# A change to a kernel

A Trainium2 kernel in raw Bass. Each change is traced through the code before it is run; then its result is given, and at the end why.

## The inputs

From the reference program:

~~~python
kernel_name = 'mk_adj_ffn_d1_adj_r2_e5c3f9'
_drawn_inputs = setup_inputs
def setup_inputs(seed: int=0):
    np.random.seed(seed)
    _w = jnp.asarray
    def _rec_inputs():
        import jax
        import jax.numpy as jnp
        _gk = jax.random.key(seed)
        x = -0.0002928 + 1 * jax.random.normal(jax.random.fold_in(_gk, 1), (2048, 512), jnp.float32)
        _w = (1.0 + jnp.arange(2048, dtype=jnp.float32)) ** (-0.5)
        _w = _w / _w.mean()
        _pij = jnp.clip(0.0078125 * _w[:, None] * _w[None, :], 0.0, 1.0)
        _a = jax.random.uniform(jax.random.fold_in(_gk, 2), (2048, 2048)) < _pij
        _af = _a.astype(jnp.float32)
        adj = _af
        return (x, adj)
    x, adj = _rec_inputs()
    def _L0_gnn_setup():
        import jax, jax.numpy as jnp
        import numpy as np
        N = 2048
        D_IN = 512
        H = 16
        DH = D_IN // H
        ALPHA = 0.2
        MASK_VAL = -65500.0
        key = jax.random.key(seed)
        ks = jax.random.split(key, 7)
        x = jax.random.normal(ks[0], (N, D_IN), dtype=jnp.float32)
        adj = jax.random.randint(ks[1], (N, N), 0, 2).astype(jnp.float32)
        s = 1.0 / np.sqrt(D_IN)
        W_seq = jax.random.normal(ks[2], (D_IN, D_IN), dtype=jnp.float32) * s
        a1 = jax.random.normal(ks[3], (DH,), dtype=jnp.float32) / np.sqrt(DH)
        a2 = jax.random.normal(ks[4], (DH,), dtype=jnp.float32) / np.sqrt(DH)
        W_out = jax.random.normal(ks[5], (D_IN, D_IN), dtype=jnp.float32) * s
        b_out = jax.random.normal(ks[6], (D_IN,), dtype=jnp.float32) * 0.01
        return {'x': x, 'adj': adj, 'W_seq': W_seq, 'a1': a1, 'a2': a2, 'W_out': W_out, 'b_out': b_out}
    _L0_gnn_all = _L0_gnn_setup()
    _L0_gnn_in = {k: v for k, v in _L0_gnn_all.items() if k in ('W_seq', 'a1', 'a2', 'W_out', 'b_out')}
    del _L0_gnn_all
    def _L0_ffn_setup():
        import jax, jax.numpy as jnp
        import numpy as np
        NUM_EXPERTS = 8
        CAPACITY_FACTOR = 1.0
        key = jax.random.key(seed)
        k1, k2, k3, k4 = jax.random.split(key, 4)
        B, S, D, E, F = (8, 1024, 512, NUM_EXPERTS, 2048)
        x = jax.random.normal(k1, (B, S, D), dtype=jnp.float32)
        router_w = jax.random.normal(k2, (D, E), dtype=jnp.float32) * D ** (-0.5)
        w1 = jax.random.normal(k3, (E, D, F), dtype=jnp.float32) * D ** (-0.5)
        w2 = jax.random.normal(k4, (E, F, D), dtype=jnp.float32) * F ** (-0.5)
        return {'x': x, 'router_w': router_w, 'w1': w1, 'w2': w2}
    _L0_ffn_all = _L0_ffn_setup()
    _L0_ffn_in = {k: v for k, v in _L0_ffn_all.items() if k in ('router_w', 'w1', 'w2')}
    del _L0_ffn_all
    return {'x': x, 'adj': adj, 'L0_gnn_W_seq': _L0_gnn_in['W_seq'], 'L0_gnn_a1': _L0_gnn_in['a1'], 'L0_gnn_a2': _L0_gnn_in['a2'], 'L0_gnn_W_out': _L0_gnn_in['W_out'], 'L0_gnn_b_out': _L0_gnn_in['b_out'], 'L0_ffn_router_w': _L0_ffn_in['router_w'], 'L0_ffn_w1': _L0_ffn_in['w1'], 'L0_ffn_w2': _L0_ffn_in['w2']}
def setup_inputs(seed=0):
    import zlib
    import numpy as np
    out = dict(_drawn_inputs(seed))
    spreads = {}
    factors = {'L0_gnn_b_out': 4.136}
    for name, (base, spread) in spreads.items():
        noise = np.random.default_rng([zlib.crc32(name.encode()), seed]).standard_normal(out[name].shape)
        drawn = base * np.exp(spread * noise) if base else spread * noise
        out[name] = jnp.asarray(drawn.astype(out[name].dtype))
    for name, factor in factors.items():
        out[name] = (out[name] * factor).astype(out[name].dtype)
    return out
~~~

## The kernel

This version passes the check below. Parts that the changes do not touch are left out, as marked.

~~~python
from contextlib import ExitStack
import concourse.bass as bass
from concourse import mybir
ALU = mybir.AluOpType
ACT = mybir.ActivationFunctionType
AX = mybir.AxisListType
F32 = mybir.dt.float32
BF16 = mybir.dt.bfloat16
F16 = mybir.dt.float16
I32 = mybir.dt.int32
U8 = mybir.dt.uint8
F8 = mybir.dt.float8e4
U32 = mybir.dt.uint32
F32R = mybir.dt.float32r
P = 128
EPS = 1e-5
ALPHA = 0.2
LO = 2048.0
SHIFT = 256.0
STEEP = 2.0 ** 100
EDGE = 112.0
OFF = 4096
DVE_TILES = (2, 5, 8, 11, 14)
def live(t, back, tiles):
    return not isinstance(t, int) or 0 <= t - back < tiles
def wait(eng, sem, count):
    if not isinstance(count, int) or count > 0:
        eng.wait_ge(sem, count)
class Steps:
    def __init__(self, eng, sem):
        self.eng, self.sem, self.base, self.n = eng, sem, 0, 0
    def done(self, ins):
        ins.then_inc(self.sem, 1)
        self.n += 1
        self.eng.wait_ge(self.sem, self.base + self.n)
def in_pairs(eng, tiles, first, last, body, steps=None, per=0, by=2):
    for t in range(first):
        body(t, t % by)
    loops = (tiles - first) // by
    if steps:
        start, steps.n, before = steps.base, 0, steps.n
        start = start + before
    with eng.Fori(0, loops) as i:
        for k in range(by):
            if steps:
                steps.base, steps.n = start + i * (by * per) + k * per, 0
            body(i * by + (first + k), k)
            assert not steps or steps.n == per, (steps.n, per)
    if steps:
        steps.base, steps.n = start + loops * by * per, 0
    for t in range(tiles, last):
        body(t, t % by)
def gnn_moe(nc, x, adj, W_seq, a1, a2, W_out, b_out, router_w, w1, w2, out):
    N, D = x.shape
    DH = a1.shape[0]
    H = D // DH
    E, _, F = w1.shape
    C = N // E
    T = N // P
    DK = D // P
    FT = F // P
    CT = C // P
    GP = FT // 2
    WC = 4
    FC = FT // WC
    DC = DH + 1
    VC = 2 * DC
    ROW = D + 4
    ACT_TILES = [j for j in range(T) if j not in DVE_TILES]
    ROW_LOADS = 4
    XB = 4
    NT, NM = 11, 8
    assert len(ACT_TILES) % NT == 0 and T % NM == 0
    s1T_dram = nc.dram_tensor("s1T_dram", (H, N), F32, kind="Internal").ap()
    slots_dram = nc.dram_tensor("slots_dram", (E * C, ROW), F32, kind="Internal").ap()
    with ExitStack() as ctx:
        def sem(name):
            return ctx.enter_context(nc.semaphore(name))
        CONST = 14336
        SIZE = 212608
        arena = ctx.enter_context(nc.sbuf_tensor("arena", [P, SIZE // 4], F32))
        cursor = [0]
        start_of = {}
        def at(offset, name, shape, dt):
            size = {F32: 4, F32R: 4, I32: 4, U32: 4, BF16: 2, F16: 2, U8: 1, F8: 1}[dt]
            n = size
            for s in shape[1:]:
                n *= s
            start_of[name] = offset
            cursor[0] = offset + (n + 31) // 32 * 32
            assert cursor[0] <= SIZE, (name, cursor[0])
            return nc.alloc_sbuf_tensor_at(name, shape, dt, offset=ARENA + offset)
        def after(name, shape, dt):
            return at(cursor[0], name, shape, dt)
        ARENA = 16512
        ident = at(0, "ident", [P, P], F32)
        ident_b = after("ident_b", [P, P], BF16)
        ones = after("ones", [H, P], F32)
        ones_b = after("ones_b", [P, P], BF16)
        earlier_b = after("earlier_b", [P, P], BF16)
        a_bc = after("a_bc", [P, 2, DH], F32)
        scores = after("scores", [P, T, 2 * H], F32)
        uu = after("uu", [P, H, T, 2], F32)
        uuV = after("uuV", [P, H, T, 2], F32)
        AA = after("AA", [P, H, T, 2], F32)
# ... lines 106 to 118 left out
        lonely = after("lonely", [P, 2], F32)
        router_sb = after("router_sb", [P, DK, E], F32)
        rden = after("rden", [P, 2, H], F32)
        logits = after("logits", [P, T, E], F32)
# ... lines 123 to 127 left out
        assert cursor[0] <= CONST, cursor[0]
        wout_sb = at(CONST, "wout_sb", [P, DK, D], F32)
        bout_bc = after("bout_bc", [P, D], F32)
        MAIN = cursor[0]
        adjT = at(MAIN, "adjT", [P, T, N], U8)
        above = [after(f"above{k}", [P, N], U8) for k in range(len(DVE_TILES))]
        relus = [after(f"relu{k}", [P, N], F8) for k in range(NT)]
# ... lines 135 to 137 left out
        both = after("both", [P, T, VC], F32)
        seq = after("seq", [P, T, D], F32)
        a_row = [after(f"a_row{k}", [P, N], F32) for k in range(2)]
        a_row_end = cursor[0]
        masks = [at(SIZE - (NM - k) * N, f"mask{k}", [P, N], U8) for k in range(NM)]
        assert a_row_end <= start_of["mask0"]
        adj_in = [at(start_of["hid"], "adj_in0", [P, N], F32), after("adj_in1", [P, N], F32)]
        adj_b = [after(f"adj_b{k}", [P, N], BF16) for k in range(2)]
        xn = [after(f"xn{k}", [P, D], F32) for k in range(2)]
        assert cursor[0] <= start_of["tables0"]
        slot_init = at(start_of["tables0"], "slot_init", [P, ROW], F32)
        w_times_a = after("w_times_a", [P, 4, DK, D // 2], F32)
        assert cursor[0] <= start_of["seq"]
        wseq_sb = at(start_of["a_row0"], "wseq_sb", [P, DK, D], F32)
        w_score = after("w_score", [P, DK, 2 * H], F32)
        assert cursor[0] <= start_of["mask0"]
        x_in = [at(start_of["mask0"] + k * D * 4, f"x_in{k}", [P, D], F32) for k in range(XB)]
        wseq_hi = at(start_of["above0"], "wseq_hi", [P, DK, D], F32R)
        wseq_lo = after("wseq_lo", [P, DK, D], F32R)
        xnT_hi = [after(f"xnT_hi{k}", [P, DK, P], F32R) for k in range(2)]
        xnT_lo = [after(f"xnT_lo{k}", [P, DK, P], F32R) for k in range(2)]
        w_score_hi = after("w_score_hi", [P, DK, 2 * H], F32R)
        w_score_lo = after("w_score_lo", [P, DK, 2 * H], F32R)
        assert cursor[0] <= start_of["hid"]
        s1T = at(start_of["mask0"], "s1T", [H, N], F32)
        assert cursor[0] + 6 * H * T * 4 <= SIZE
        sumB = [after(f"sumB{k}", [P, H, T], F32) for k in range(6)]
        rows = at(MAIN, "rows", [P, T, ROW], F32)
        heads = [after(f"heads{k}", [P, D], F32) for k in range(2)]
        headsT = [after(f"headsT{k}", [P, DK, P], F32) for k in range(2)]
        z = [after(f"z{k}", [P, D], F32) for k in range(2)]
        xn2 = [after(f"xn2_{k}", [P, D], F32) for k in range(2)]
        xn2T = [after(f"xn2T{k}", [P, DK, P], F32) for k in range(2)]
        assert cursor[0] <= start_of["hid"], (cursor[0], start_of["hid"])
        def parts(offset, name, shape):
            raw = at(offset, f"{name}_raw", shape, F32)
            lo = at(offset, f"{name}_lo", shape, F32R)
            return raw, after(f"{name}_hi", shape, F32R), lo
        W_BASE = SIZE - 2 * WC * 2 * FC * D * 4
        w2_raw, w2_hi, w2_lo = zip(*(parts(W_BASE + c * 2 * FC * D * 4, f"w2_{c}", [P, FC, D]) for c in range(WC)))
        w1_raw, w1_hi, w1_lo = zip(*(parts(W_BASE + (WC + c) * 2 * FC * D * 4, f"w1_{c}", [P, DK, F // WC]) for c in range(WC)))
        xT_hi = [at(CONST, "xT_hi0", [P, DK, C], F32R), after("xT_hi1", [P, DK, C], F32R)]
        xT_lo = [after(f"xT_lo{k}", [P, DK, C], F32R) for k in range(2)]
        h_raw, h_hi, h_lo = parts(cursor[0], "h", [P, FT, C])
        slot_rows = [after("slot_rows0", [P, ROW], F32)]
# ... lines 183 to 185 left out
        assert cursor[0] <= W_BASE, (cursor[0], W_BASE)
        ez = [at(start_of["scores"], "ez0", [P, D], F32), at(start_of["uu"], "ez1", [P, D], F32)]
        rt = [at(start_of["heads0"] + 512 * k, f"rt{k}", [P, T, E], F32) for k in range(8)]
        rt1 = [at(start_of["heads0"] + 4096 + 64 * k, f"rt1_{k}", [P, T], F32) for k in range(6)]
        cum_b = at(start_of["heads0"] + 4608, "cum_b", [P, T, E], BF16)
        oh_b = at(start_of["heads0"] + 4864, "oh_b", [P, T, E], BF16)
        ps = ctx.enter_context(nc.psum_tensor("ps", [P, 8, 512], F32))
        node_ps = ps[:, :, :].rearrange("p b (i c) -> p (b i) c", i=2)
        pool_step, dve_step = sem("pool_step"), sem("dve_step")
        consts = sem("consts")
        wseq_in, a_in, slot_init_out = sem("wseq_in"), sem("a_in"), sem("slot_init_out")
        x_loaded = [sem(f"x_loaded{k}") for k in range(XB)]
        adj_loaded = [sem(f"adj_loaded{k}") for k in range(2)]
        wa_products = sem("wa_products")
        xn_ready, deg_ready, adjb_ready = sem("xn_ready"), sem("deg_ready"), sem("adjb_ready")
        xn_turned, adj_turned0, adj_turned1 = sem("xn_turned"), sem("adj_turned0"), sem("adj_turned1")
        centered, xnT_hi_ready, scores_ready = sem("centered"), sem("xnT_hi_ready"), sem("scores_ready")
        wseq_hi_ready, wseq_ready, w_score_ready = sem("wseq_hi_ready"), sem("wseq_ready"), sem("w_score_ready")
        xnT_ready, adjT_half0, adjT_half1 = sem("xnT_ready"), sem("adjT_half0"), sem("adjT_half1")
        seq_product, seq_ready = sem("seq_product"), sem("seq_ready")
        s1_turned, s1T_ready, s1T_out = sem("s1_turned"), sem("s1T_ready"), sem("s1T_out")
        bmax_ready, bmax_turned = sem("bmax_ready"), sem("bmax_turned")
        bdiag_ready, bmax_spread = sem("bdiag_ready"), sem("bmax_spread")
        var_ready, dev_ready = sem("var_ready"), sem("dev_ready")
        args_ready, exps_ready, factors_ready = sem("args_ready"), sem("exps_ready"), sem("factors_ready")
        a_row_in = [sem(f"a_row_in{k}") for k in range(2)]
        relu_ready, above_ready = sem("relu_ready"), sem("above_ready")
        mask_ready, mask_used = sem("mask_ready"), sem("mask_used")
        value_ready, table_ready = sem("value_ready"), sem("table_ready")
# ... lines 215 to 233 left out
        def wait_apart(eng, sem, count):
            wait(eng, sem, count)
            if not isinstance(count, int):
                eng.sem_inc(waited, 1)
        def times_a(eng, i):
            half = slice(i // 2 * (D // 2), (i // 2 + 1) * (D // 2))
            for d in range(DK):
                ins = eng.tensor_tensor(w_times_a[:, i, d, :].rearrange("p (h c) -> p h c", c=DH),
                                        wseq_sb[:, d, half].rearrange("p (h c) -> p h c", c=DH),
                                        a_bc[:, i % 2, :].unsqueeze(1).broadcast_to([P, H // 2, DH]), ALU.mult)
            return ins
        block = ctx.enter_context(nc.Block())
        @block.sync
        def _(sp):
            sp.dma_start(wseq_sb[:], W_seq.rearrange("(k p) n -> p k n", p=P)).then_inc(wseq_in, 16)
            for i, a in enumerate((a1, a2)):
                sp.dma_start(a_bc[:, i, :], a.rearrange("(o d) -> o d", o=1).broadcast_to([P, DH])).then_inc(a_in, 16)
            sp.dma_start(router_sb[:], router_w.rearrange("(k p) e -> p k e", p=P)).then_inc(a_in, 16)
            def load(t, m):
                k = m % 2
                wait(sp, xn_ready, t - XB + 1)
                sp.dma_start(x_in[m][:], x[bass.ds(t * P, P), :]).then_inc(x_loaded[m], 16)
                wait(sp, deg_ready, t - 1)
                sp.dma_start(adj_in[k][:], adj[bass.ds(t * P, P), :]).then_inc(adj_loaded[k], 16)
            in_pairs(sp, T, XB, T, load, by=XB)
            sp.wait_ge(consts, 8)
# ... lines 260 to 264 left out
            sp.wait_ge(slot_init_out, 16)
            sp.wait_ge(seq_ready, T)
            def load_a(h, k):
                wait(sp, mask_ready, (h - 1) * T)
                sp.dma_start(a_row[k][:], s1T_dram[bass.ds(h, 1), :].broadcast_to([P, N])).then_inc(a_row_in[k], 16)
            in_pairs(sp, H, 2, H, load_a)
            sp.dma_start(wout_sb[:], W_out.rearrange("(k p) n -> p k n", p=P)).then_inc(post_in, 16)
# ... lines 272 to 278 left out
            def load_w1(e, c):
                sp.dma_start(w1_raw[c][:], w1[bass.ds(e, 1), :, c * (F // WC):(c + 1) * (F // WC)]
                             .rearrange("o (k p) f -> p (o k) f", p=P)).then_inc(w1_in[c], 16)
            def load_w2(e, c):
                sp.dma_start(w2_raw[c][:], w2[bass.ds(e, 1), c * FC * P:(c + 1) * FC * P, :]
                             .rearrange("o (k p) d -> p (o k) d", p=P)).then_inc(w2_in[c], 16)
# ... lines 285 to 287 left out
            def store(t, k):
                sp.wait_ge(row_ready, t + 1)
                sp.dma_start(out[bass.ds(t * P, P), :], rows[:, bass.ds(t, 1), 0:D].rearrange("p o d -> p (o d)")).then_inc(x1_out, 16)
            in_pairs(sp, T, 2, T, store)
            sp.wait_ge(heads_ready, T)
            for c in range(WC - 1):
                load_w2(0, c)
            def load_slots(e, k):
                for c in range(CT):
                    wait(sp, y_out[c], 16 * (e - 1))
                for c in range(CT):
                    sp.dma_start(slot_rows[CT * k + c][:], slots_dram[bass.ds(e * C + c * P, P), :]).then_inc(slot_in[k], 16)
            sp.wait_ge(scattered, 16 * T)
            load_slots(0, 0)
            load_slots(1, 1)
            def refill(e, k, more=True):
                for c in range(WC):
                    sp.wait_ge(h_product, (e - 1) * GP + (c + 1) * (GP // WC))
                    load_w1(e, c)
                for c in range(WC):
                    if c < WC - 1:
                        sp.wait_ge(w2_used, (e - 1) * (WC - 1) + c + 1)
                    else:
                        sp.wait_ge(y_product, e * CT)
                    load_w2(e, c)
                if more:
                    load_slots(e + 1, 1 - k)
# ... lines 315 to 322 left out
        def _(pool):
            pool.memset(ident[:], 0.0).then_inc(pool_step, 1)
            pool.memset(ones_b[:], 1.0).then_inc(consts, 1)
            pool.memset(ones[:], 1.0).then_inc(consts, 1)
            pool.memset(slot_init[:], 0.0).then_inc(pool_step, 1)
            pool.wait_ge(pool_step, 2)
            pool.affine_select(out=ident[:], in_=ident[:], compare_op=ALU.not_equal, fill=1.0, base=0,
                               pattern=[[-1, P]], channel_multiplier=1).then_inc(consts, 1)
            pool.memset(slot_init[:].bitcast(I32)[:, D + 1:D + 2], OFF).then_inc(consts, 1)
            pool.wait_ge(consts, 3)
            pool.tensor_copy(ident_b[:], ident[:]).then_inc(consts, 1)
            pool.affine_select(out=earlier_b[:], in_=ones_b[:], compare_op=ALU.is_gt, fill=0.0, base=0,
                               pattern=[[1, P]], channel_multiplier=-1).then_inc(consts, 1)
            pool.iota(first8_i[:], pattern=[[-1, E]], base=E, channel_multiplier=0).then_inc(consts, 1)
            pool.iota(rank8_i[:], pattern=[[C, E]], base=0, channel_multiplier=0).then_inc(consts, 1)
            pool.wait_ge(wseq_in, 16)
            pool.wait_ge(a_in, 48)
            for i in range(2, 4):
                times_a(pool, i).then_inc(wa_products, 1)
            pool.wait_ge(rows_in, 16 * ROW_LOADS)
            pool.iota(rows[:].bitcast(I32)[:, :, D + 1], pattern=[[P, T]], base=0, channel_multiplier=1).then_inc(token_number, 1)
            pool.wait_ge(token_number, 1)
            pool.wait_ge(slots_ready, 1)
            pool.wait_ge(row_ready, T)
            for t in range(T):
                pool.indirect_dma_start(slots_dram, bass.IndirectOffsetOnAxis(slot_i[:, t:t + 1], 0), rows[:, t, :], None,
                                        bounds_check=E * C - 1, oob_is_err=False).then_inc(scattered, 16)
            pool.wait_ge(x1_out, 16 * T)
            for e in range(E):
                for c in range(CT):
                    n = e * CT + c
                    pool.wait_ge(y_ready, n + 1)
                    pool.indirect_dma_start(out, bass.IndirectOffsetOnAxis(slot_rows[n % (2 * CT)][:].bitcast(U32)[:, D + 1:D + 2], 0),
                                            y[c][:], None, bounds_check=N - 1, oob_is_err=False).then_inc(y_out[c], 16)
            for c in range(CT):
                pool.wait_ge(y_out[c], 16 * E)
        @block.scalar
        def _(act):
            act.wait_ge(wseq_in, 16)
            act.activation(wseq_hi[:], wseq_sb[:], ACT.Copy).then_inc(wseq_hi_ready, 1)
            def prepare(t, m):
                k, q = m % 2, 1 - m % 2
                if live(t, 0, T):
                    wait(act, adj_turned1, t - 1)
                    act.wait_ge(adj_loaded[k], (t // 2 + 1) * 16 if isinstance(t, int) else (t - k) * 8 + 16)
                    act.activation(adj_b[k][:], adj_in[k][:], ACT.Copy, accum_out=deg[:, k:k + 1]).then_inc(deg_ready, 1)
                    act.wait_ge(centered, t + 1)
                    wait(act, xn_turned, t - 1)
                    act.activation(xn[k][:], x_in[m][:], ACT.Identity, bias=mean[:, k:k + 1]).then_inc(xn_ready, 1)
                if live(t, 1, T):
                    act.wait_ge(xn_turned, t)
                    wait(act, seq_product, t - 2)
                    act.activation(xnT_hi[q][:].rearrange("p a b -> p (a b)"), ps[:, q, :], ACT.Copy).then_inc(xnT_hi_ready, 1)
                    act.wait_ge(adj_turned0, t)
                    act.activation(adjT[:, 0:T // 2, bass.ds((t - 1) * P, P)],
                                   ps[:, 4, :].bitcast(BF16).rearrange("p (j i) -> p j i", i=P), ACT.Copy).then_inc(adjT_half0, 1)
                if live(t, 3, T):
                    act.wait_ge(seq_product, t - 2)
                    act.activation(seq[:, bass.ds(t - 3, 1), :].rearrange("p o d -> p (o d)"), ps[:, 2 + q, :], ACT.Copy).then_inc(seq_ready, 1)
            in_pairs(act, T, XB, T + 3, prepare, by=XB)
            act.wait_ge(var_ready, 1)
            act.activation(newton[1][:], newton[0][:], ACT.Sqrt).then_inc(dev_ready, 1)
            for g in range(4):
                act.wait_ge(s1_turned, g + 1)
                act.activation(s1T[:, g * 512:(g + 1) * 512], ps[0:H, g, :], ACT.Copy).then_inc(s1T_ready, 1)
            act.wait_ge(args_ready, 1)
            act.activation(sumB[2][:], sumB[0][:], ACT.Exp).then_inc(exps_ready, 1)
            act.activation(sumB[3][:], sumB[0][:], ACT.Exp, scale=ALPHA).then_inc(exps_ready, 1)
            act.wait_ge(args_ready, 3)
            act.activation(AA[:, :, :, 0], sumB[4][:], ACT.Exp, scale=1.0 - ALPHA).then_inc(exps_ready, 1)
            act.activation(AA[:, :, :, 1], sumB[5][:], ACT.Exp, scale=ALPHA - 1.0).then_inc(exps_ready, 1)
            def evacuate_low(h):
                wait(act, head_done, h)
                for half in range(2):
                    act.wait_ge(head_summed, h * 2 + half + 1)
                    s = slice(half * T // 2, (half + 1) * T // 2)
                    act.activation(both[:, s, :], node_ps[:, s, VC:2 * VC], ACT.Copy, scale=1.0 / LO).then_inc(lo_ready, 1)
            def head(h, k):
                for n, j in enumerate(ACT_TILES):
                    if n == 0:
                        act.wait_ge(a_row_in[k], (h // 2 + 1) * 16 if isinstance(h, int) else (h - k) * 8 + 16)
                        act.wait_ge(value_ready, h + 1)
                    wait_apart(act, mask_ready, (h if n >= NT else h - 1) * T + ACT_TILES[n - NT] + 1)
                    act.activation(relus[n % NT][:], a_row[k][:], ACT.Relu, scale=STEEP, bias=steep_now[:, k, j:j + 1],
                                   saturate=False).then_inc(relu_ready, 1)
                    if n == 3 and live(h, 1, H):
                        evacuate_low(h - 1)
            head(0, 0)
# ... lines 411 to 415 left out
            def post(t, k):
                q = 1 - k
                if live(t, 0, T):
                    act.wait_ge(heads_turned, t + 1)
                    wait(act, proj_product, t - 1)
                    act.activation(headsT[k][:].rearrange("p a b -> p (a b)"), ps[:, k, :], ACT.Copy).then_inc(headsT_ready, 1)
                if live(t, 5, T):
                    act.wait_ge(xn2_turned, t - 4)
                    wait(act, logit_product, t - 6)
                    act.activation(xn2T[q][:].rearrange("p a b -> p (a b)"), ps[:, 4 + q, :], ACT.Copy).then_inc(xn2T_ready, 1)
                if live(t, 3, T):
                    act.wait_ge(z_ready, t - 2)
                    wait(act, row_ready, t - 4)
                    act.activation(ez[q][:], z[q][:], ACT.Exp).then_inc(ez_ready, 1)
                if live(t, 4, T):
                    act.wait_ge(mean_ready, t - 3)
                    wait(act, xn2_turned, t - 5)
                    act.activation(xn2[k][:], ez[k][:], ACT.Identity, bias=mean[:, k:k + 1]).then_inc(xn2_ready, 1)
                    act.activation(rows[:, bass.ds(t - 4, 1), 0:D].rearrange("p o d -> p (o d)"), ez[k][:], ACT.Copy).then_inc(row_ready, 1)
            in_pairs(act, T, 8, T + 7, post)
            act.wait_ge(var_ready, 2)
# ... lines 437 to 439 left out
            def turn_slots(e, k):
                for c in range(CT):
                    act.wait_ge(sx_turned, e * CT + c + 1)
                    act.activation(xT_hi[k][:, :, c * P:(c + 1) * P],
                                   ps[:, 6 + c, :].rearrange("p (a b) -> p a b", b=P), ACT.Copy).then_inc(xT_hi_ready, 1)
            def first_part(hi, raw, loaded, e):
                act.wait_ge(loaded, e * 16 + 16)
                act.activation(hi[:], raw[:], ACT.Copy).then_inc(w_hi_ready, 1)
            def expert(e, k, more):
                for g in range(GP):
                    act.wait_ge(h_product, e * GP + g + 1)
                    for dst in (h_raw, h_hi):
                        ins = act.activation(dst[:, 2 * g:2 * g + 2, :].rearrange("p a b -> p (a b)"), ps[:, g % 4, :], ACT.Gelu_apprx_tanh)
                    ins.then_inc(h_hi_ready, 1)
                    if g % 2 == 0:
                        first_part(w2_hi[g // 2], w2_raw[g // 2], w2_in[g // 2], e)
                if more:
                    turn_slots(e + 1, 1 - k)
                    for c in range(WC):
                        first_part(w1_hi[c], w1_raw[c], w1_in[c], e + 1)
# ... lines 460 to 470 left out
        def _(dve):
            steps = Steps(dve, dve_step)
            def copy(dst, src):
                return dve.tensor_scalar(dst, src, 1.0, None, ALU.mult)
            def negative_mean(src, k, t, used, count, ready):
                st = stats[:, k, :]
                steps.done(dve.bn_stats(st, src))
                wait(dve, used, count)
                dve.tensor_scalar(mean[:, k:k + 1], st[:, 1:2], st[:, 4:5], -0.5, ALU.add, ALU.mult).then_inc(ready, 1)
                copy(tile_stats[:, bass.ds(t, 1), :].rearrange("p o c -> p (o c)"), st)
            def inverse_deviation(st, nth):
                a, b = newton[0], newton[1]
                steps.done(dve.tensor_tensor(a[:], st[:, :, 2], st[:, :, 5], ALU.add))
                steps.done(dve.tensor_scalar(a[:], a[:], 1.0 / D, EPS, ALU.mult, ALU.add))
                steps.done(dve.tensor_tensor(b[:], st[:, :, 1], st[:, :, 4], ALU.subtract))
                steps.done(dve.tensor_tensor(b[:], b[:], b[:], ALU.mult))
                dve.scalar_tensor_tensor(out=a[:], in0=b[:], scalar=0.25, in1=a[:], op0=ALU.mult, op1=ALU.add).then_inc(var_ready, 1)
                dve.wait_ge(dev_ready, nth)
                steps.done(dve.reciprocal(rstd[:], newton[1][:]))
                steps.done(dve.tensor_tensor(newton[1][:], rstd[:], rstd[:], ALU.mult))
                steps.done(dve.scalar_tensor_tensor(out=newton[1][:], in0=newton[1][:], scalar=-0.5, in1=newton[0][:], op0=ALU.mult, op1=ALU.mult))
                steps.done(dve.scalar_tensor_tensor(out=rstd[:], in0=newton[1][:], scalar=1.5, in1=rstd[:], op0=ALU.add, op1=ALU.mult))
            def sum_w_times_a(i):
                for d in range(DK):
                    ins = dve.tensor_reduce(w_score[:, d, (i % 2) * H + (i // 2) * (H // 2):(i % 2) * H + (i // 2 + 1) * (H // 2)],
                                            w_times_a[:, i, d, :].rearrange("p (h c) -> p h c", c=DH), AX.X, ALU.add)
                return ins
            dve.wait_ge(wseq_in, 16)
            dve.wait_ge(a_in, 48)
            for i in range(2):
                steps.done(times_a(dve, i))
                sum_w_times_a(i)
            def prepare(t, m):
                k, q = m % 2, 1 - m % 2
                if live(t, 3, T):
                    dve.wait_ge(seq_product, t - 2)
                    copy(scores[:, bass.ds(t - 3, 1), :].rearrange("p o d -> p (o d)"), ps[:, 6 + q, 0:2 * H]).then_inc(scores_ready, 1)
                if live(t, 0, T):
                    dve.wait_ge(x_loaded[m], (t // XB + 1) * 16 if isinstance(t, int) else (t - m) * (16 // XB) + 16)
                    negative_mean(x_in[m][:], k, t, xn_ready, t - 1, centered)
                    if isinstance(t, int) and t == 0:
                        dve.wait_ge(wseq_hi_ready, 1)
                        dve.tensor_tensor(wseq_lo[:], wseq_sb[:], wseq_hi[:].bitcast(F32), ALU.subtract).then_inc(wseq_ready, 1)
                    dve.wait_ge(deg_ready, t + 1)
                    steps.done(dve.tensor_scalar(lonely[:, k:k + 1], deg[:, k:k + 1], 0.0, None, ALU.is_equal))
                    dve.tensor_scalar(adj_b[k][:], adj_b[k][:], lonely[:, k:k + 1], EDGE, ALU.add, ALU.mult).then_inc(adjb_ready, 1)
                if live(t, 1, T):
                    dve.wait_ge(xnT_hi_ready, t)
                    wait(dve, seq_product, t - 2)
                    dve.tensor_tensor(xnT_lo[q][:].rearrange("p a b -> p (a b)"), ps[:, q, :],
                                      xnT_hi[q][:].rearrange("p a b -> p (a b)").bitcast(F32), ALU.subtract).then_inc(xnT_ready, 1)
                    dve.wait_ge(adj_turned1, t)
                    copy(adjT[:, T // 2:T, bass.ds((t - 1) * P, P)],
                         ps[:, 5, :].bitcast(BF16).rearrange("p (j i) -> p j i", i=P)).then_inc(adjT_half1, 1)
                if isinstance(t, int) and t == 1:
                    for i in range(2, 4):
                        dve.wait_ge(wa_products, i - 1)
                        ins = sum_w_times_a(i)
                    steps.done(ins)
                    steps.done(copy(w_score_hi[:], w_score[:]))
                    dve.tensor_tensor(w_score_lo[:], w_score[:], w_score_hi[:].bitcast(F32), ALU.subtract).then_inc(w_score_ready, 1)
            in_pairs(dve, T, XB, T + 3, prepare, steps, 2, by=XB)
            inverse_deviation(tile_stats, 1)
            dve.wait_ge(scores_ready, T)
            steps.done(dve.tensor_tensor(scores[:], scores[:], rstd[:].unsqueeze(2).broadcast_to([P, T, 2 * H]), ALU.mult))
            dve.tensor_reduce(bmax[:], scores[:, :, H:2 * H].rearrange("p t h -> p h t"), AX.X, ALU.max).then_inc(bmax_ready, 1)
            dve.wait_ge(bmax_turned, 1)
            steps.done(dve.tensor_reduce(bmaxT[:], ps[0:H, 4, 0:P], AX.X, ALU.max))
            dve.tensor_scalar(bdiag[:], ident[0:H, 0:H], bmaxT[:, 0:1], None, ALU.mult).then_inc(bdiag_ready, 1)
            dve.wait_ge(bmax_spread, 1)
            steps.done(dve.tensor_copy(B_bc[:], ps[:, 5, 0:H]))
            B_all = B_bc[:].unsqueeze(2).broadcast_to([P, H, T])
            s1 = scores[:, :, 0:H].rearrange("p t h -> p h t")
            s2 = scores[:, :, H:2 * H].rearrange("p t h -> p h t")
            dve.tensor_tensor(sumB[0][:], s2, B_all, ALU.subtract).then_inc(args_ready, 1)
            steps.done(dve.tensor_tensor(sumB[1][:], s1, B_all, ALU.add))
            dve.tensor_scalar(sumB[4][:], sumB[1][:], 0.0, None, ALU.min).then_inc(args_ready, 1)
            dve.tensor_scalar(sumB[5][:], sumB[1][:], 0.0, None, ALU.max).then_inc(args_ready, 1)
            dve.tensor_scalar(neg_b[:], s2, -1.0, None, ALU.mult)
            dve.tensor_scalar(steep_b[:], s2, STEEP, None, ALU.mult).then_inc(factors_ready, 1)
            dve.wait_ge(exps_ready, 2)
            dve.tensor_scalar(uu[:, :, :, 0], sumB[2][:], SHIFT * LO, None, ALU.mult)
            steps.done(dve.tensor_scalar(uu[:, :, :, 1], sumB[3][:], -SHIFT * LO, None, ALU.mult))
            steps.done(dve.tensor_tensor(uuV[:], uu[:], rstd[:].unsqueeze(1).unsqueeze(3).broadcast_to([P, H, T, 2]), ALU.mult))
            dve.wait_ge(seq_ready, T)
            def values(h, k):
                dve.tensor_scalar(steep_now[:, k, :], steep_b[:, bass.ds(h, 1), :].rearrange("p o t -> p (o t)"), 1.0, None, ALU.mult)
                v = value[:].rearrange("p t (b c) -> p t b c", b=2)
                u, uV = (a[:, bass.ds(h, 1), :, :].rearrange("p o t b -> p (o t) b") for a in (uu, uuV))
                dve.tensor_tensor(v[:, :, :, 0:DH], seq[:, :, bass.ds(h * DH, DH)].unsqueeze(2).broadcast_to([P, T, 2, DH]),
                                  uV.unsqueeze(3).broadcast_to([P, T, 2, DH]), ALU.mult)
                dve.tensor_copy(v[:, :, :, DH], u).then_inc(value_ready, 1)
            def split(h, k):
                dve.wait_ge(value_ready, h + 1)
                tb = tables[k]
                steps.done(dve.tensor_scalar(tb[:, :, 0:VC], value[:], 1.0 / LO, None, ALU.mult))
                steps.done(dve.scalar_tensor_tensor(out=tb[:, :, VC:2 * VC], in0=tb[:, :, 0:VC], scalar=-LO, in1=value[:],
                                                    op0=ALU.mult, op1=ALU.add))
                dve.tensor_scalar(tb[:, :, 2 * VC:3 * VC].rearrange("p t (b c) -> p t b c", b=2),
                                  tb[:, :, 0:2 * VC].rearrange("p t (b c) -> p t b c", b=2)[:, :, :, DC:VC],
                                  -1.0, None, ALU.mult).then_inc(table_ready, 1)
            def combine(h):
                for half in range(2):
                    s = slice(half * T // 2, (half + 1) * T // 2)
                    dve.wait_ge(lo_ready, h * 2 + half + 1)
                    ins = dve.tensor_tensor(both[:, s, :], node_ps[:, s, 0:VC], both[:, s, :], ALU.add).then_inc(sums_free, 1)
            def weigh(h):
                dve.wait_ge(sums_free, h * 2 + 4)
                b4 = both[:].rearrange("p t (b c) -> p t b c", b=2)
                A = AA[:, bass.ds(h, 1), :, :].rearrange("p o t b -> p (o t) b").unsqueeze(3).broadcast_to([P, T, 2, DC])
                steps.done(dve.tensor_tensor(b4, b4, A, ALU.mult))
                dve.tensor_tensor(hid[:, :, bass.ds(h, 1), :].rearrange("p t o c -> p t (o c)"), b4[:, :, 0, :], b4[:, :, 1, :],
                                  ALU.add).then_inc(head_done, 1)
            dve.sem_inc(sums_free, 2)
# ... lines 585 to 592 left out
            def head(h, k):
                def compare(d):
                    j = DVE_TILES[d]
                    dve.tensor_scalar(above[d][:], a_row[k][:], neg_b[:, bass.ds(h, 1), j:j + 1].rearrange("p o q -> p (o q)"),
                                      EDGE, ALU.is_gt, ALU.mult).then_inc(above_ready, 1)
                dve.wait_ge(a_row_in[k], (h // 2 + 1) * 16 if isinstance(h, int) else (h - k) * 8 + 16)
                compare(0)
                r = d = 0
                for j in range(T):
# ... lines 602 to 611 left out
                    dve.tensor_tensor(masks[j % NM][:].bitcast(I32), source[:].bitcast(I32), adjT[:, j, :].bitcast(I32),
                                      ALU.bitwise_and).then_inc(mask_ready, 1)
                    if j == 3 and live(h, 1, H):
                        combine(h - 1)
                    if j == 7 and live(h, 1, H):
# ... lines 617 to 638 left out
            def post(t, k):
                q = 1 - k
                if live(t, 7, T):
                    dve.wait_ge(logit_product, t - 6)
                    copy(logits[:, bass.ds(t - 7, 1), :].rearrange("p o e -> p (o e)"), ps[:, 6 + q, 0:E]).then_inc(logits_ready, 1)
                if live(t, 0, T):
                    hd = hid[:, bass.ds(t, 1), :, :].rearrange("p o h c -> p (o h) c")
# ... lines 646 to 672 left out
            top_all = top[:].unsqueeze(2).broadcast_to([P, T, E])
            dve.tensor_tensor(rt[0][:], logits[:], top_all, ALU.subtract).then_inc(top_gap, 1)
            dve.tensor_copy(first8[:], first8_i[:])
            dve.tensor_copy(rank8[:], rank8_i[:])
# ... lines 677 to 701 left out
            def norm_slots(e, k):
                dve.wait_ge(slot_in[k], (e // 2 + 1) * 16 * CT if isinstance(e, int) else (e - k) * 8 * CT + 16 * CT)
                for c in range(CT):
                    wait(dve, sx_turned, (e - 1) * CT + c + 1)
                    r = slot_rows[CT * k + c]
                    dve.tensor_scalar(slot_xn[c][:], r[:, 0:D], r[:, D + 2:D + 3], r[:, D + 3:D + 4], ALU.subtract, ALU.mult).then_inc(sx_ready, 1)
            def second_part(lo, raw, hi, count):
                dve.wait_ge(w_hi_ready, count)
                dve.tensor_tensor(lo[:], raw[:], hi[:].bitcast(F32), ALU.subtract).then_inc(w_ready, 1)
            def turn_slots(e, k):
                for c in range(CT):
                    s = slice(c * P, (c + 1) * P)
                    dve.wait_ge(xT_hi_ready, e * CT + c + 1)
                    dve.tensor_tensor(xT_lo[k][:, :, s], ps[:, 6 + c, :].rearrange("p (a b) -> p a b", b=P),
                                      xT_hi[k][:, :, s].bitcast(F32), ALU.subtract).then_inc(xT_ready, 1)
            def expert(e, k, more):
                for g in range(GP):
                    pair = slice(2 * g, 2 * g + 2)
                    dve.wait_ge(h_hi_ready, e * GP + g + 1)
                    dve.tensor_tensor(h_lo[:, pair, :], h_raw[:, pair, :], h_hi[:, pair, :].bitcast(F32), ALU.subtract).then_inc(h_ready, 1)
                    if g % 2 == 0:
                        second_part(w2_lo[g // 2], w2_raw[g // 2], w2_hi[g // 2], e * 2 * WC + WC + g // 2 + 1)
# ... lines 724 to 747 left out
        def _(pe):
            pe.wait_ge(consts, 8)
            pe.wait_ge(wseq_in, 16)
            def turn(dst_bank, src, ready):
                for d in range(DK):
                    ins = pe.transpose(ps[:, dst_bank, d * P:(d + 1) * P], src[:, d * P:(d + 1) * P], ident[:])
                ins.then_inc(ready, 1)
            def product(dst, a_hi, a_lo, b_hi, b_lo, first, last):
                for n, (a, b) in enumerate(((a_hi, b_hi), (a_hi, b_lo), (a_lo, b_hi))):
                    ins = pe.matmul(dst, a, b, start=first and n == 0, stop=last and n == 2, skip_group_check=True)
                return ins
            def prepare(t, k):
                q = 1 - k
                if live(t, 1, T):
                    pe.wait_ge(xn_ready, t)
                    wait(pe, xnT_ready, t - 2)
                    turn(q, xn[q], xn_turned)
                    pe.wait_ge(adjb_ready, t)
                    for half, (left, turned) in enumerate(((adjT_half0, adj_turned0), (adjT_half1, adj_turned1))):
                        wait(pe, left, t - 1)
                        bank = ps[:, 4 + half, :].bitcast(BF16)
                        for j in range(T // 2):
                            jt = half * (T // 2) + j
                            ins = pe.transpose(bank[:, j * P:(j + 1) * P], adj_b[q][:, jt * P:(jt + 1) * P], ident_b[:])
                        ins.then_inc(turned, 1)
                if live(t, 2, T):
                    if isinstance(t, int) and t == 2:
                        pe.wait_ge(wseq_ready, 1)
                    pe.wait_ge(xnT_ready, t - 1)
                    wait(pe, seq_ready, t - 3)
                    for d in range(DK):
                        product(ps[:, 2 + k, :], xnT_hi[k][:, d, :], xnT_lo[k][:, d, :], wseq_hi[:, d, :], wseq_lo[:, d, :], d == 0, d == DK - 1)
                    if isinstance(t, int) and t == 2:
                        pe.wait_ge(w_score_ready, 1)
                    wait(pe, scores_ready, t - 3)
                    for d in range(DK):
                        ins = product(ps[:, 6 + k, 0:2 * H], xnT_hi[k][:, d, :], xnT_lo[k][:, d, :], w_score_hi[:, d, :], w_score_lo[:, d, :],
                                      d == 0, d == DK - 1)
                    ins.then_inc(seq_product, 1)
            in_pairs(pe, T, 4, T + 3, prepare)
            pe.wait_ge(seq_ready, T)
            pe.wait_ge(scores_ready, T)
            pe.wait_ge(adjT_half0, T)
            pe.wait_ge(adjT_half1, T)
            pe.wait_ge(bmax_ready, 1)
            pe.transpose(ps[0:H, 4, 0:P], bmax[:], ident[:]).then_inc(bmax_turned, 1)
            for g in range(4):
                for t in range(4 * g, 4 * g + 4):
                    ins = pe.transpose(ps[0:H, g, (t % 4) * P:(t % 4 + 1) * P], scores[:, t, 0:H], ident[:])
                ins.then_inc(s1_turned, 1)
                if g == 0:
                    pe.wait_ge(bdiag_ready, 1)
                    pe.matmul(ps[:, 5, 0:H], ones[:], bdiag[:], start=True, stop=True).then_inc(bmax_spread, 1)
            pe.wait_ge(s1T_ready, 4)
# ... lines 802 to 825 left out
            def post(t, k):
                q = 1 - k
                if live(t, 2, T):
                    pe.wait_ge(headsT_ready, t - 1)
                    wait(pe, z_ready, t - 3)
                    for d in range(DK):
                        ins = pe.matmul(ps[:, 2 + k, :], headsT[k][:, d, :], wout_sb[:, d, :], start=(d == 0), stop=(d == DK - 1))
                    ins.then_inc(proj_product, 1)
                if live(t, 6, T):
                    pe.wait_ge(xn2T_ready, t - 5)
                    wait(pe, logits_ready, t - 7)
                    for d in range(DK):
                        ins = pe.matmul(ps[:, 6 + k, 0:E], xn2T[k][:, d, :], router_sb[:, d, :], start=(d == 0), stop=(d == DK - 1))
                    ins.then_inc(logit_product, 1)
                if live(t, 0, T):
                    pe.wait_ge(heads_ready, t + 1)
                    wait(pe, headsT_ready, t - 1)
                    turn(k, heads[k], heads_turned)
                if live(t, 5, T):
                    pe.wait_ge(xn2_ready, t - 4)
                    wait(pe, xn2T_ready, t - 6)
# ... lines 847 to 852 left out
            def turn_slots(e):
                for c in range(CT):
                    pe.wait_ge(sx_ready, e * CT + c + 1)
                    wait(pe, xT_ready, (e - 1) * CT + c + 1)
                    turn(6 + c, slot_xn[c], sx_turned)
# ... lines 858 to 897 left out
_INS = ["x", "adj", "L0_gnn_W_seq", "L0_gnn_a1", "L0_gnn_a2", "L0_gnn_W_out", "L0_gnn_b_out",
        "L0_ffn_router_w", "L0_ffn_w1", "L0_ffn_w2"]
def kernel(**inputs):
# ... lines 901 to 906 left out
    for name in _INS:
        a = _np.ascontiguousarray(inputs[name])
        arrays[f"in_{name}_dram"] = a
        args.append(nc.dram_tensor(f"in_{name}_dram", a.shape, _mybir.dt.from_np(a.dtype), kind="ExternalInput").ap())
    out = nc.dram_tensor("out_0_dram", inputs["x"].shape, _mybir.dt.float32, kind="ExternalOutput").ap()
# ... lines 912 to 915 left out
~~~

## The check

Each version is built for the chip and then run in the instruction-level simulator with its race detector on. The run must end, and the outputs must be finite and agree with the reference within bounds. A version can fail by a data race, a semaphore race, a deadlock, NaN or inf, wrong values, a read of memory that it has not written, or a refusal by the build. The simulator fills memory that was never written with NaN and refuses most reads of bytes that still belong to an earlier tile.

## Change 1, to the kernel above

~~~diff
--- before.py
+++ after.py
@@ -152,12 +152,11 @@
         w_score = after("w_score", [P, DK, 2 * H], F32)
         assert cursor[0] <= start_of["mask0"]
         x_in = [at(start_of["mask0"] + k * D * 4, f"x_in{k}", [P, D], F32) for k in range(XB)]
-        wseq_hi = at(start_of["above0"], "wseq_hi", [P, DK, D], F32R)
-        wseq_lo = after("wseq_lo", [P, DK, D], F32R)
+        HC = D // 2
+        wcat_hi = at(start_of["above0"], "wcat_hi", [P, DK, 2, HC + H], F32R)
+        wcat_lo = after("wcat_lo", [P, DK, 2, HC + H], F32R)
         xnT_hi = [after(f"xnT_hi{k}", [P, DK, P], F32R) for k in range(2)]
         xnT_lo = [after(f"xnT_lo{k}", [P, DK, P], F32R) for k in range(2)]
-        w_score_hi = after("w_score_hi", [P, DK, 2 * H], F32R)
-        w_score_lo = after("w_score_lo", [P, DK, 2 * H], F32R)
         assert cursor[0] <= start_of["hid"]
         s1T = at(start_of["mask0"], "s1T", [H, N], F32)
         assert cursor[0] + 6 * H * T * 4 <= SIZE
@@ -359,7 +358,7 @@
         @block.scalar
         def _(act):
             act.wait_ge(wseq_in, 16)
-            act.activation(wseq_hi[:], wseq_sb[:], ACT.Copy).then_inc(wseq_hi_ready, 1)
+            act.activation(wcat_hi[:, :, :, 0:HC], wseq_sb[:].rearrange("p k (g c) -> p k g c", c=HC), ACT.Copy).then_inc(wseq_hi_ready, 1)
             def prepare(t, m):
                 k, q = m % 2, 1 - m % 2
                 if live(t, 0, T):
@@ -378,7 +377,7 @@
                                    ps[:, 4, :].bitcast(BF16).rearrange("p (j i) -> p j i", i=P), ACT.Copy).then_inc(adjT_half0, 1)
                 if live(t, 3, T):
                     act.wait_ge(seq_product, t - 2)
-                    act.activation(seq[:, bass.ds(t - 3, 1), :].rearrange("p o d -> p (o d)"), ps[:, 2 + q, :], ACT.Copy).then_inc(seq_ready, 1)
+                    act.activation(seq[:, bass.ds(t - 3, 1), :].rearrange("p o (g c) -> p (o g) c", g=2), ps[:, 2 + q::4, 0:HC], ACT.Copy).then_inc(seq_ready, 1)
             in_pairs(act, T, XB, T + 3, prepare, by=XB)
             act.wait_ge(var_ready, 1)
             act.activation(newton[1][:], newton[0][:], ACT.Sqrt).then_inc(dev_ready, 1)
@@ -504,13 +503,14 @@
                 k, q = m % 2, 1 - m % 2
                 if live(t, 3, T):
                     dve.wait_ge(seq_product, t - 2)
-                    copy(scores[:, bass.ds(t - 3, 1), :].rearrange("p o d -> p (o d)"), ps[:, 6 + q, 0:2 * H]).then_inc(scores_ready, 1)
+                    copy(scores[:, bass.ds(t - 3, 1), :].rearrange("p o (g h) -> p (o g) h", g=2), ps[:, 2 + q::4, HC:HC + H]).then_inc(scores_ready, 1)
                 if live(t, 0, T):
                     dve.wait_ge(x_loaded[m], (t // XB + 1) * 16 if isinstance(t, int) else (t - m) * (16 // XB) + 16)
                     negative_mean(x_in[m][:], k, t, xn_ready, t - 1, centered)
                     if isinstance(t, int) and t == 0:
                         dve.wait_ge(wseq_hi_ready, 1)
-                        dve.tensor_tensor(wseq_lo[:], wseq_sb[:], wseq_hi[:].bitcast(F32), ALU.subtract).then_inc(wseq_ready, 1)
+                        dve.tensor_tensor(wcat_lo[:, :, :, 0:HC], wseq_sb[:].rearrange("p k (g c) -> p k g c", c=HC),
+                                          wcat_hi[:, :, :, 0:HC].bitcast(F32), ALU.subtract).then_inc(wseq_ready, 1)
                     dve.wait_ge(deg_ready, t + 1)
                     steps.done(dve.tensor_scalar(lonely[:, k:k + 1], deg[:, k:k + 1], 0.0, None, ALU.is_equal))
                     dve.tensor_scalar(adj_b[k][:], adj_b[k][:], lonely[:, k:k + 1], EDGE, ALU.add, ALU.mult).then_inc(adjb_ready, 1)
@@ -527,8 +527,9 @@
                         dve.wait_ge(wa_products, i - 1)
                         ins = sum_w_times_a(i)
                     steps.done(ins)
-                    steps.done(copy(w_score_hi[:], w_score[:]))
-                    dve.tensor_tensor(w_score_lo[:], w_score[:], w_score_hi[:].bitcast(F32), ALU.subtract).then_inc(w_score_ready, 1)
+                    ws = w_score[:].rearrange("p k (g h) -> p k g h", g=2)
+                    steps.done(copy(wcat_hi[:, :, :, HC:HC + H], ws))
+                    dve.tensor_tensor(wcat_lo[:, :, :, HC:HC + H], ws, wcat_hi[:, :, :, HC:HC + H].bitcast(F32), ALU.subtract).then_inc(w_score_ready, 1)
             in_pairs(dve, T, XB, T + 3, prepare, steps, 2, by=XB)
             inverse_deviation(tile_stats, 1)
             dve.wait_ge(scores_ready, T)
@@ -775,14 +776,13 @@
                         pe.wait_ge(wseq_ready, 1)
                     pe.wait_ge(xnT_ready, t - 1)
                     wait(pe, seq_ready, t - 3)
-                    for d in range(DK):
-                        product(ps[:, 2 + k, :], xnT_hi[k][:, d, :], xnT_lo[k][:, d, :], wseq_hi[:, d, :], wseq_lo[:, d, :], d == 0, d == DK - 1)
+                    wait(pe, scores_ready, t - 3)
                     if isinstance(t, int) and t == 2:
                         pe.wait_ge(w_score_ready, 1)
-                    wait(pe, scores_ready, t - 3)
-                    for d in range(DK):
-                        ins = product(ps[:, 6 + k, 0:2 * H], xnT_hi[k][:, d, :], xnT_lo[k][:, d, :], w_score_hi[:, d, :], w_score_lo[:, d, :],
-                                      d == 0, d == DK - 1)
+                    for g in range(2):
+                        for d in range(DK):
+                            ins = product(ps[:, 2 + k + 4 * g, 0:HC + H], xnT_hi[k][:, d, :], xnT_lo[k][:, d, :],
+                                          wcat_hi[:, d, g, :], wcat_lo[:, d, g, :], d == 0, d == DK - 1)
                     ins.then_inc(seq_product, 1)
             in_pairs(pe, T, 4, T + 3, prepare)
             pe.wait_ge(seq_ready, T)
~~~

### Trace

1. The hunks in order.
 - Allocation: `wseq_hi/lo` and `w_score_hi/lo` become `wcat_hi/lo` `[P, DK, 2, HC + H]`, F32R, at `above0`.
 - Scalar, first copy: writes `wcat_hi[..., 0:HC]`, increments `wseq_hi_ready`.
 - Scalar `prepare`: the `seq` copy reads `ps[:, 2 + q::4, 0:HC]` instead of bank 2+q.
 - Vector `prepare`: the `scores` copy reads `ps[:, 2 + q::4, HC:HC + H]` instead of bank 6+q. The lo part and the score weights go to `wcat`.
 - Tensor `prepare`: two groups into banks 2+k and 6+k, 272 columns each. The `scores_ready` and `w_score_ready` waits move ahead of them.

2. Space and shapes. D = 512 and H = 16, so HC = 256 and HC + H = 272. One `wcat` takes 4·2·272·4 = 8704 bytes. Before, `wseq` took 8192 and `w_score` 4·32·4 = 512, also 8704. The end before `hid` is unchanged. A group of 272 fp32 is 1088 bytes, within one 2 KiB bank. `wcat_hi[:, d, g, :]` is contiguous.

3. Is the column order right? `sum_w_times_a(i)` writes at `(i % 2) * H + (i // 2) * (H // 2)`, so columns 0:16 hold a1 for all heads and 16:32 hold a2. `"p k (g h) -> p k g h"` puts a1 in g=0 and a2 in g=1. The `scores` view `"p o (g h) -> p (o g) h"` returns them to 0:16 and 16:32. The `seq` view puts g=0 in columns 0:256 and g=1 in 256:512. For q=0 the bank slice is 2, 6; for q=1 it is 3, 7. Both operands are [P,2,256] for `seq` and [P,2,16] for `scores`. Values agree.

4. Is every byte of `wcat` written before use? Columns 0:256 of hi come from scalar, of lo from vector after `wseq_hi_ready`. Columns 256:272 come from vector at t=1: `steps.done(copy(wcat_hi[:, :, :, HC:HC + H], ws))`, then the subtract with `w_score_ready`. Tensor waits for `wseq_ready` 1 and `w_score_ready` 1 at t=2 before any product. Closed.

5. Can the earlier `w_score_ready` wait close a cycle? Vector at t=1 needs `deg_ready` 2, `xnT_hi_ready` 1, `adj_turned1` 1 and Pool's `wa_products` 2. The turns of tile 0 come from tensor step t=1; Pool needs only loads. None needs `seq_product`. The first `seq_product` wait is at t=3. No cycle. `steps` still counts two in each loop body, since the t=1 extras are static.

6. Are the accumulation groups sound? Each bank receives one group at a time: for g=0, d=0..3 with three matmuls each, `start` only at d=0, n=0; then g=1 in another bank. The zero region is one bank, so neither clears the other. `seq_product` is on the last matmul of g=1, and the Trainium skill says matmuls complete in program order, so it covers both banks.

7. Reuse of the banks. Tensor step t writes tile t-2 into 2+k and 6+k. The last tile there was t-4. `wait(pe, seq_ready, t - 3)` and `wait(pe, scores_ready, t - 3)` both precede the first group. At t=4 they require 1: tile 0 read by both engines. At t=17 they require 14, tile 13. Write after read closes.

8. Two readers now share each bank: scalar reads columns 0:256 of banks 2+q and 6+q, vector reads 256:272 of the same banks. Formerly scalar had 2+q and vector 6+q. The Trainium skill's PSUM page states that two different engines among tensor, scalar and vector on one bank and quadrant collide, a scalar read with a vector read included, even at disjoint columns. Does anything order the two reads?

9. Middle trips, for example t=8. Vector step 8 issues the `scores` copy of tile 5 first, then `bn_stats` with a wait on its completion, then the mean with `centered` 9. Scalar step 8 executes `act.wait_ge(centered, t + 1)` with 9 before its `seq` copy of tile 5. The vector page says a next op does not start until the pipe empties, and the vector queue is strict FIFO, so `centered` comes after the copy. The same path holds for t=3 to 15.

10. Tail trips t=16, 17, 18: `live(t, 0, T)` is false, so the `centered` path is gone.
 - t=16, tile 13, banks 3 and 7: scalar waits `xn_turned` 16, `adj_turned0` 16, `seq_product` 14. Tensor's step 16 turns need `xn_ready` 16, `xnT_ready` 14, `adjb_ready` 16 and `adjT_half0` 15; vector's step 16 copy is behind none of them.
 - t=17, tile 14, banks 2 and 6: `live(17, 1, 16)` is also false. Vector executes only `dve.wait_ge(seq_product, t - 2)` with 15 and the `scores` copy. Scalar executes only `act.wait_ge(seq_product, t - 2)` with 15 and the `seq` copy. One increment releases both.
 - t=18, tile 15, banks 3 and 7: the same, both released by `seq_product` 16.

11. Could timing keep them apart at t=18? Both engines have only the previous tile's evacuation before it, then sit on the same semaphore while tensor runs 24 matmuls for tile 15. Both then start in bank 3, all 128 partitions, scalar streaming 256 columns and vector 16. No semaphore in either direction lies between them: `seq_ready` and `scores_ready` are consumed by tensor, and vector waits for `seq_ready` T only later, before `values`.

12. Do other printed handovers tolerate such a pair? `xnT_lo` waits `xnT_hi_ready` before reading bank q; `combine` waits `lo_ready` per half, banks 0–3 and 4–7; `turn_slots` on vector waits `xT_hi_ready`. These keep scalar and vector off a common bank, so they give no sign that a shared read is accepted. Parts of `post`, `head` and `expert` are left out and unchanged here.

13. Weighing. Layout, space, weights, accumulation, bank reuse and waits close. The finding is the unordered scalar and vector reads of banks 2/6 and 3/7 at tiles 13 to 15, certain to be released together at t=17 or 18. No bytes are in conflict, so values stay right if a checker counts only pairs with a write; that is the main uncertainty. By the bank rule as stated, the forecast is a PSUM bank conflict in the preparation tail.

Verdict before the run: it fails with a data race (chance of passing: 42 in 100).

### Result

The version failed with a data race.

~~~text
PsumBankConflict: PSUM bank conflict (core 0): Activation READ(ps) and the earlier DVE READ(ps) both use PSUM bank 3, partitions 0-31, and nothing orders them: the earlier instruction is DVE instruction #151 and engine Activation is only synchronized with DVE instructions through #148.
Prior Instruction I-1973 : DVE TensorScalarPtr wait:S[seq_product]>=14 out=[dt.float32@scores_55_set+416:[[512, 128], [1, 32]]] in=[dt.float32@ps_set+1792:[[4096, 128], [2048, 2], [1, 16]], 1] op0=AluOpType.mult reverse0=False op1=AluOpType.bypass reverse1=False apply_transpose=False is_tensor_scalar_addr=False is_scalar_tensor_tensor=False is_tensor_tensor_scan=False negate_second_output=False  update:S[scores_ready]++1
Current Instruction I-969 : ACT Activation wait:S[seq_product]>=14 out=[dt.float32@seq_106_set+6656:[[8192, 128], [1, 512]]] in=[dt.float32@ps_set+1536:[[4096, 128], [2048, 2], [1, 256]], 0, 1, 0] func=ActivationFunctionType.Copy  update:S[seq_ready]++1
~~~

## Trying a fix

Steps 10 and 13 found this fault. `seq_product` >= 14 is t=16, tile 13: vector's `scores` read (DVE #151) and scalar's `seq` read share bank 3, while scalar is synchronized only through #148. Scalar must wait for that tile's `scores_ready`; vector already reads early in its step.

~~~diff
--- before.py
+++ after.py
@@ -378,4 +378,5 @@
                 if live(t, 3, T):
                     act.wait_ge(seq_product, t - 2)
+                    act.wait_ge(scores_ready, t - 2)
                     act.activation(seq[:, bass.ds(t - 3, 1), :].rearrange("p o (g c) -> p (o g) c", g=2), ps[:, 2 + q::4, 0:HC], ACT.Copy).then_inc(seq_ready, 1)
             in_pairs(act, T, XB, T + 3, prepare, by=XB)
~~~

Tile t-3 makes `scores_ready` equal t-2, so scalar reads banks 2+q and 6+q after vector at every step, tail included. Tensor waits for both counts before rewriting the pair. The new risk is a cycle, but vector's copy opens its step and needs only `seq_product` t-2 and work that scalar released by step t-1. All `scores_ready` increments come in order from vector. Values and space are unchanged, so a pass is likely. Chance of passing: 93 in 100.

The patched version passed the check.

The run confirms that scalar's wait for `scores_ready` t-2 orders the pair and closes no cycle; the patched version was not run on a chip. The patch cures the fault. It gives up the overlap of the two reads in the tail; at t=3 to 15 `centered` already ordered them. The forecast's "needs only" is false: to reach step t, vector also waits for tensor's `adj_turned1` t-1 and for `x_loaded`.

## Why change 1 failed

The Trainium skill's PSUM page gives the rule: two engines may not touch one bank and quadrant unordered, two reads included. Before change 1 scalar read bank 2+q and vector bank 6+q, so separate banks protected the copies in the tail too. A chip is harmed when the reads overlap: the page measured error 1004 and mostly wrong data, at disjoint columns as well. This kernel on a chip: not run.

The trace in hindsight. Steps 8 and 10 decided it: step 8 found the shared banks, and step 10 found `centered` gone from t=16 on, where the reported pair lies. The counts recomputed hold: 8704 bytes, 24 matmuls, 14 at t=17.

Step 9 is false where it says "a next op does not start until the pipe empties": the vector page adds that an op which is not held starts earlier. Its conclusion fits the run, whose first report is t=16.

Step 13 says too much with "certain to be released together": one increment satisfies both waits, but an engine may still be busy with earlier work when it comes. The finding needs only that nothing orders the two reads. The doubt in step 13, whether only pairs with a write count, is settled: read against read is refused. Step 12 named left-out parts, but the finding does not rest on them.

To carry over. When a change moves two engines' operands into one PSUM bank and quadrant, check that a semaphore orders even their reads on every trip. Include the drain trips where a `live` guard drops the block that carried the ordering.
